# State-space mixer, cross-attention and gated feed-forward layer, each followed by normalisation

A Trainium2 kernel in raw Bass, and a series of changes to it. Each change is traced through the code, then its result is given.

The kernel handles 8 batches of 128 tokens with 512 features. Its first part projects tokens tile by tile, applies a four-tap convolution and SiLU, builds decay matrices from scanned time steps, and adds the normalised output products of 8 groups into `acc`. Its second part runs attention over 32 chunks: the tensor engine forms scores in PSUM, the vector engine masks them and takes maxima, the scalar engine computes exponentials, and the tensor engine turns these. Its last part is a gated feed-forward network in two halves of four batches, whose down-projection is added to `acc`, normalised and written out. Each engine runs its own instruction stream, and between engines counted semaphores alone order accesses to shared SBUF buffers and PSUM banks.

## The inputs

The reference program's inputs, by name, type and shape:

~~~text
x: float32 [8, 128, 512]
ctx_1024: float32 [8, 128, 128]
mask_SxS2_ff0: float32 [128, 128]
L0_attn_in_proj_w: float32 [18560, 512]
L0_attn_conv_w: float32 [10240, 1, 4]
L0_attn_conv_b: float32 [10240]
L0_attn_dt_bias: float32 [128]
L0_attn_A_log: float32 [128]
L0_attn_D: float32 [128]
L0_attn_norm_w: float32 [8192]
L0_attn_out_proj_w: float32 [512, 8192]
L0_ffn_W_gate: float16 [1792, 512]
L0_ffn_W_up: float16 [1792, 512]
L0_ffn_W_down: float16 [512, 1792]
~~~

## The kernel

This version passes the check below. Parts that the changes do not touch are left out, as marked.

~~~python
from contextlib import ExitStack
import numpy as np
import concourse.bass as bass
from concourse import mybir
F32 = mybir.dt.float32
F32R = mybir.dt.float32r
F16 = mybir.dt.float16
BF16 = mybir.dt.bfloat16
ALU = mybir.AluOpType
ACT = mybir.ActivationFunctionType
AX = mybir.AxisListType
P = 128
BATCH = 8
SEQ = 128
HID = 512
TOK = BATCH * SEQ
KD = HID // P
HALF = 512
HB = HALF // SEQ
HEADS = 128
HD = 64
GROUPS = 8
TILES = HEADS * HD // P
TPG = TILES // GROUPS
TPH = 4
TAPS = 4
EPS = 1e-5
NEVER = -3.0e38
WARM = 14
GATE0, HS0, B0, C0, DT0 = 0, TILES, 2 * TILES, 2 * TILES + GROUPS, 2 * TILES + 2 * GROUPS
PER = TPG + 1
STEPS = GROUPS * PER
def holds_bc(s):
    return s % PER == 0
def tile_at(s):
    return s - s // PER - 1
def conv_at(s):
    return 2 * s + 2 * ((s + PER - 1) // PER)
KV = 8
REP = 4
AD = 16
FF = 1792
MT = FF // P
CHUNKS = BATCH * KD
VW = 32
X2_STEPS = (25, 27, 29, 31)
FAR = 3.0e38
def build(nc, x_nat, x_t, w_in, conv_w, conv_b, dt_bias, a_log, d_skip, norm_w, w_out, ctx_nat, ctx_t, attn_mask,
          w_gate, w_up, w_down, out):
    cum_dram = nc.dram_tensor("cum_scratch", [HEADS + 2, 2, HALF], F32).ap()
    ctx = ExitStack()
    with ctx:
        def sem(name):
            return ctx.enter_context(nc.semaphore(name))
        def sb(name, shape, dt, stack=ctx):
            return stack.enter_context(nc.sbuf_tensor(name, shape, dt))
        def bank(name):
            return ctx.enter_context(nc.psum_tensor(name, [P, HALF], F32))
# ... lines 59 to 67 left out
        def sb2(name, shape, dt):
            return sb(name, shape, dt, s2)
# ... lines 70 to 103 left out
        def sb3(name, shape, dt):
            return sb(name, shape, dt, s3)
# ... lines 106 to 119 left out
        q_t = [sb3(f"q_t{i}", [P, KD, SEQ], F32) for i in range(2)]
        k_bd = [k_bd0, sb3("k_bd1", [P, REP, SEQ], F32)]
        pvs = [sb3(f"pvs{i}", [P, HALF], F32) for i in range(2)]
        att = sb3("att", [P, 2, 256], F32)
        rec = sb3("rec", [P, 2, REP, REP, 1], F32)
        neg_max = sb3("neg_max", [P, 3, 2 * REP], F32)
        half_stats = sb3("half_stats", [P, 2, 6], F32)
        stats = [sb3(f"stats{i}", [P, BATCH, 6], F32) for i in range(3)]
        mv = [sb3(f"mv{i}", [P, BATCH, 2], F32) for i in range(3)]
        rstd = [sb3(f"rstd{i}", [P, BATCH], F32) for i in range(3)]
        pr2 = sb3("pr2", [P, 2 * REP, SEQ], F32)
        pr_t2 = sb3("pr_t2", [P, 2, HALF], F32)
        sb3("fill_w", [P, 752], F32)
# ... lines 133 to 142 left out
        S = {n: sem(n) for n in (
# ... lines 144 to 159 left out
        W_IN = [S["w_in0"], S["w_in1"]]
        BC_IN = [S["bc_in0"], S["bc_in1"]]
        WO_IN = [S["wo_in0"], S["wo_in1"]]
        WD_IN = [S["wd_in0"], S["wd_in1"]]
        Y_ST = [S["y_st0"], S["y_st1"]]
        XT_IN = [S[f"xt_in{k}"] for k in range(KD)]
        def need(eng, semaphore, value):
            if value > 0:
                eng.wait_ge(semaphore, value)
        def wait_alone(eng, semaphore, value):
            eng.wait_ge(semaphore, value)
            eng.sem_inc(S["passed"], 1)
        def half(ap, h):
            return ap[:, h * HB:(h + 1) * HB, :]
        def flat(ap):
            return ap.rearrange("p b s -> p (b s)")
        x_raw = g_acc[:, :, :].rearrange("p (k h) s -> p k (h s)", k=KD)
        dt_v, dt_u, dt_w, dt_l = (x_raw[:, k, :] for k in range(KD))
        def mm3(eng, ps, whi, wlo, xhi, xlo, k, n):
            eng.matmul(ps, whi, xhi, start=(k == 0), stop=False)
            eng.matmul(ps, whi, xlo, start=False, stop=False)
            return eng.matmul(ps, wlo, xhi, start=False, stop=(k == n - 1))
        def project(eng, ps, slot, sub, h, ks=range(KD)):
            t0, t1 = h * HALF, (h + 1) * HALF
            for k in ks:
                ins = mm3(eng, ps[:, :], w_hi[slot][:, sub, k, :], w_lo[slot][:, sub, k, :],
                          x_hi[:, k, t0:t1], x_lo[:, k, t0:t1], k, KD)
            return ins
        def tap_ap(ps, h, j):
            src = ps[:, :].rearrange("p (b s) -> p b s", s=SEQ)[:, :, 0:SEQ - j]
            return src, conv[h][:, :, j:SEQ]
        S_PS = (ps_hs, ps_dec)
        LAST_PS = ps_hs + ps_gate + ps_dec + ps_gate
        PV_PS = ps_y[0]
        BACK_PS = ps_y[1]
# ... lines 195 to 197 left out
            def w_tile(dst, e):
                return sp.dma_start(dst, w_in[e])
# ... lines 200 to 206 left out
            def cum_load(t, bh):
                src = cum_dram[2 * t:2 * t + 2, bh, :].unsqueeze(0).broadcast_to([P, 2, HALF])
                sp.dma_start(cum_bc[bh][:, :, :], src).then_inc(BC_IN[bh], 16)
# ... lines 210 to 275 left out
        def _(pool):
# ... lines 277 to 282 left out
            def w_lo_part(slot, subs):
                return gp.tensor_tensor(w_lo[slot][:, subs], w_raw[slot][:, subs],
                                        w_hi[slot][:, subs].bitcast(F32), ALU.subtract)
            def split(s):
                slot = s % 2
                wait_alone(pool, W_IN[slot], 32 * (s // 2) + 32)
                if s >= 2:
                    pool.wait_ge(S["gate_ps"], 2 * s - 2)
                gp.tensor_copy(w_hi[slot][:, :], w_raw[slot][:, :]).then_inc(S["w_hi_ok"], 1)
                pool.wait_ge(S["w_hi_ok"], s + 1)
                w_lo_part(slot, slice(0, 2)).then_inc(S["w_lo_ok"], 1)
            def keep_causal(t, bh):
                wait_alone(pool, BC_IN[bh], 16 * t + 16)
                part = cum_bc[bh][:, :, :].rearrange("p e (b s) -> p (e b) s", s=SEQ)
                gp.affine_select(out=part, in_=part, compare_op=ALU.is_ge, fill=NEVER, base=0,
                                 pattern=[[0, 2 * HB], [1, SEQ]], channel_multiplier=-1).then_inc(S["causal"], 1)
# ... lines 299 to 305 left out
            def add_square(t, bh):
                wait_alone(pool, S["sq_ok"], 2 * t + bh + 1)
                part = sq_acc[:, bh * HALF:(bh + 1) * HALF]
                if t % TPG == 0:
                    if t:
                        wait_alone(pool, S["ss_ps"], t // TPG)
                    gp.tensor_copy(part, sq_tmp[:, bh, :]).then_inc(S["sq_add"], 1)
                else:
                    pool.wait_ge(S["sq_add"], 2 * t + bh - 1)
                    gp.tensor_tensor(part, part, sq_tmp[:, bh, :], ALU.add).then_inc(S["sq_add"], 1)
            pool.wait_ge(S["ones_ok"], 1)
            gp.tensor_copy(ones_r[:, :], ones[:, :]).then_inc(S["ones_r_ok"], 1)
# ... lines 318 to 326 left out
            pool.wait_ge(S["wdt_hi"], 1)
            w_lo_part(1, slice(0, 1)).then_inc(S["wdt_lo"], 1)
            pool.wait_ge(S["w_lo_ok"], 1)
            pool.wait_ge(S["ps_dt"], 2)
            split(1)
            pool.wait_ge(S["a_exp"], 1)
            gp.tensor_scalar(a_col[:, :], a_col[:, :], -1.0, None, ALU.mult).then_inc(S["dt_pool"], 1)
            pool.wait_ge(S["dt_dve"], 2)
            pool.wait_ge(S["dt_act"], 6)
            gp.tensor_tensor(dt_l, dt_l, dt_u, ALU.subtract).then_inc(S["dt_pool"], 1)
            pool.wait_ge(S["dt_pool"], 2)
            gp.tensor_tensor(dt_v, dt_v, dt_l, ALU.add).then_inc(S["dt_pool"], 1)
            pool.wait_ge(S["dt_pool"], 3)
            gp.tensor_scalar(dt_v, dt_v, 100.0, 0.0, ALU.min, ALU.max).then_inc(S["dt_pool"], 1)
            pool.wait_ge(S["dt_pool"], 4)
            gp.tensor_tensor(dt_u, dt_v, a_col[:, 0:1].broadcast_to([P, TOK]), ALU.mult).then_inc(S["dt_pool"], 1)
            pool.wait_ge(S["dt_dve"], 2 + BATCH)
            split(2)
            for bh in range(2):
                keep_causal(0, bh)
                differences(0, bh)
            split(3)
            for s in range(STEPS):
# ... lines 350 to 366 left out
                if j == 0 and t:
                    wait_alone(pool, S["o_ps"], BATCH * (t // TPH))
                wait_alone(pool, S["wo_sc_ok"], t + 1)
                gp.tensor_copy(wo_hi[:, j, :], wo_sc[:, t % 2, :]).then_inc(S["wo_hi_ok"], 1)
                pool.wait_ge(S["wo_hi_ok"], t + 1)
                gp.tensor_tensor(wo_lo[:, j, :], wo_sc[:, t % 2, :], wo_hi[:, j, :].bitcast(F32),
                                 ALU.subtract).then_inc(S["wo_lo_ok"], 1)
            pool.wait_ge(S["gate_ps"], 2 * STEPS)
            gp.memset(v_ext[:, :, :, :], 0.0).then_inc(S["v_zero"], 1)
# ... lines 376 to 382 left out
            pool.wait_ge(S["kbd_m"], 2)
            gp.tensor_tensor(kbd_mask[:, 0, :], kbd_mask[:, 0, :], kbd_mask[:, 1, :], ALU.add).then_inc(S["kbd_m"], 1)
            pool.wait_ge(S["v_zero"], 1)
            gp.memset(v_ext[:, :, :, AD:AD + 1], 1.0).then_inc(S["v_ones"], 1)
# ... lines 387 to 392 left out
            def powers(stage, cols):
                pool.wait_ge(S[f"mv{stage}"], cols.stop)
                gp.tensor_scalar(rstd[stage - 1][:, cols], mv[stage - 1][:, cols, 1], EPS, None, ALU.add)\
                    .then_inc(S[f"eps{stage}"], 1)
                pool.wait_ge(S[f"eps{stage}"], 1 + (cols.stop == BATCH))
                gp.tensor_tensor(rstd[stage - 1][:, cols], rstd[stage - 1][:, cols], minus_half[:, cols], ALU.pow)\
                    .then_inc(S[f"pow{stage}"], 1)
            for i in range(CHUNKS):
                need(pool, S["s_ps"], 2 * i - 2)
                gp.tensor_tensor(k_bd[i % 2][:, :, :],
                                 k_rep[:, i // KD, i % KD, :].unsqueeze(1).broadcast_to([P, REP, SEQ]),
                                 kbd_mask[:, 0, :].unsqueeze(2).broadcast_to([P, REP, SEQ]),
                                 ALU.mult).then_inc(S["kbd_ok"], 1)
                if i == 4:
                    powers(1, slice(2, HB))
                if i == 9:
                    powers(1, slice(HB, BATCH))
                if i == 25:
                    powers(2, slice(0, HB))
            pool.wait_ge(S["acc_ok"], BATCH * GROUPS)
            pool.wait_ge(S["o_ps"], 2 * BATCH * GROUPS)
            for m in range(MT):
                wait_alone(pool, WD_IN[m % 2], 16 * (m // 2) + 16)
                gp.tensor_copy(wd_sb[:, m, :], wd_raw[:, m % 2, :]).then_inc(S["wd_ok"], 1)
            powers(2, slice(HB, BATCH))
        @block.scalar
        def _(act):
            sc = nc.scalar
            act.wait_ge(S["wdt_in"], 16)
            sc.activation(w_hi[1][:, 0], w_raw[1][:, 0], ACT.Copy).then_inc(S["wdt_hi"], 1)
            for k in range(KD):
                act.wait_ge(XT_IN[k], 16)
                sc.activation(x_hi[:, k, :], x_raw[:, k, :], ACT.Copy).then_inc(S["x_hi_ok"], 1)
            act.wait_ge(W_IN[0], 32)
            sc.activation(w_hi[0][:, :], w_raw[0][:, :], ACT.Copy).then_inc(S["w_hi_ok"], 1)
            act.wait_ge(S["par_in"], 16 * 7)
            sc.activation(a_col[:, :], a_col[:, :], ACT.Exp).then_inc(S["a_exp"], 1)
            act.wait_ge(S["x_lo_ok"], KD)
            for h in range(2):
                act.wait_ge(S["ps_dt"], h + 1)
                sc.activation(dt_u[:, h * HALF:(h + 1) * HALF], ps_y[h][:, :], ACT.Abs, bias=dtb_col[:, :])\
                    .then_inc(S["dt_act"], 1)
            act.wait_ge(S["dt_act"], 2)
            sc.activation(dt_u, dt_u, ACT.Exp, scale=-1.0).then_inc(S["dt_act"], 1)
            for h in range(2):
                sc.activation(dt_v[:, h * HALF:(h + 1) * HALF], ps_y[h][:, :], ACT.Relu, bias=dtb_col[:, :])\
                    .then_inc(S["dt_act"], 1)
            def conv_channels(s, sub):
                if holds_bc(s):
                    return TILES + (0, GROUPS)[sub] + s // PER
                return tile_at(s)
            def first_tap(s, sub, h):
# ... lines 445 to 451 left out
                sc.activation(flat(conv[h][:, :, :]), (ps_hs, ps_gate)[sub][h][:, :], ACT.Identity,
                              bias=cbias[:, at:at + 1], scale=cw[:, at, TAPS - 1:TAPS]).then_inc(S["c_ok"], 1)
            def slot_free(s, h):
                if s < 2:
# ... lines 456 to 460 left out
            def silu(s, sub, h):
                c = conv_at(s) + 2 * sub + h
                slot_free(s, h)
                act.wait_ge(S["tap"], 3 * c + 3)
                sc.activation(half((hs, sg)[sub][s % 2], h), conv[h][:, :, :], ACT.Silu).then_inc(S["silu_ok"], 1)
            def gate(s, h):
                slot_free(s, h)
                act.wait_ge(S["gate_ps"], 2 * s + h + 1)
                sc.activation(flat(half(sg[s % 2], h)), ps_gate[h][:, :], ACT.Silu).then_inc(S["sg_ok"], 1)
            def decay(t, q):
                bh, e = q // 2, q % 2
# ... lines 472 to 483 left out
            def root_group(g):
                act.wait_ge(S["rstd_v"], g + 1)
                sc.activation(rstd_g[:, :], rstd_g[:, :], ACT.Sqrt).then_inc(S["rstd_root"], 1)
# ... lines 487 to 495 left out
            def scale_out(t):
                act.wait_ge(WO_IN[t % 2], 16 * (t // 2) + 16)
                need(act, S["wo_lo_ok"], t - 1)
                sc.activation(wo_sc[:, t % 2, :], wo_raw[:, t % 2, :], ACT.Copy, scale=nw[:, t:t + 1])\
                    .then_inc(S["wo_sc_ok"], 1)
# ... lines 501 to 564 left out
            def root(stage, n, cols):
                act.wait_ge(S[f"var{stage}"], n + 1)
                part = rstd[stage - 1][:, cols]
                sc.activation(part, part, ACT.Sqrt).then_inc(S[f"root{stage}"], 1)
            def keep_queries(b):
                act.wait_ge(S["q_ps"], b + 1)
                need(act, S["s_ps"], 2 * KD * (b - 1))
                sc.activation(q_t[b % 2][:, :, :].rearrange("p k s -> p (k s)"), PV_PS[:, :], ACT.Copy,
                              scale=-AD ** -0.5).then_inc(S["q_sb"], 1)
            def exponentials(i, par):
                act.wait_ge(S["s_max"], 2 * i + par + 1)
                for r in range(REP):
                    n = par * REP + r
                    e = sc.activation(pr[i % 3][:, n, :], pr[i % 3][:, n, :], ACT.Exp, scale=-1.0,
                                      bias=neg_max[:, i % 3, n:n + 1])
                e.then_inc(S["p_exp"], 1)
            def keep_turned(i):
                act.wait_ge(S["pt_ps"], 2 * i + 1)
                need(act, S["pv_ps"], 2 * (i - 3) + 2)
                sc.activation(pr_t[i % 3][:, 0, :], ps_gate[0][:, :], ACT.Copy).then_inc(S["pt_a"], 1)
            def keep_values(n):
                act.wait_ge(S["pv_ps"], 4 * n + 4)
                need(act, S["back_ps"], n - 1)
                sc.activation(pvs[n % 2][:, :], PV_PS[:, :], ACT.Copy).then_inc(S["pvs_ok"], 1)
            def x2_high(b, ps):
                act.wait_ge(S["x2_tr"], b + 1)
                sc.activation(x2_hi[:, :, b * SEQ:(b + 1) * SEQ], ps[:, :].rearrange("p (k s) -> p k s", k=KD),
                              ACT.Copy).then_inc(S["x2_hi_ok"], 1)
            root(1, 0, slice(0, 2))
            keep_queries(0)
            sc.activation(rstd[2][:, 0:1], ones[:, 0:1], ACT.Exp).then_inc(S["exp_table"], 1)
            act.wait_ge(S["g_ok"], 2 * TILES)
            for i in range(1, CHUNKS + 3):
                if 0 <= i - 3 < CHUNKS:
                    keep_turned(i - 3)
                if i % KD == 1 and 1 < i // KD + 1 < BATCH:
                    keep_queries(i // KD + 1)
                if i - 1 < CHUNKS:
                    exponentials(i - 1, 0)
                if i in X2_STEPS:
                    x2_high(X2_STEPS.index(i), BACK_PS)
                if i % 2 == 0 and i >= 6:
                    keep_values((i - 6) // 2)
                if i - 1 < CHUNKS:
                    exponentials(i - 1, 1)
                if i == 1:
                    keep_queries(1)
            def hidden(hf, m):
                i = hf * MT + m
                act.wait_ge(S["gate4_ps"], i + 1)
                need(act, S["h_ok"], i - 1)
                sc.activation(sil[:, i % 2, :], ps_hs[i % 2][:, :], ACT.Silu).then_inc(S["sil_ok"], 1)
                act.wait_ge(S["h_ok"], i + 1)
                sc.activation(h_hi[:, m, :], h_f[:, i % 2, :], ACT.Copy).then_inc(S["h_hi_ok"], 1)
            for hf in range(2):
                for m in range(MT):
# ... lines 621 to 628 left out
        def _(dve):
# ... lines 630 to 637 left out
            def taps(s, sub, h):
                c = conv_at(s) + 2 * sub + h
                at = TILES + (0, GROUPS)[sub] + s // PER if holds_bc(s) else tile_at(s)
                dve.wait_ge(S["c_ok"], c + 1)
                for n in range(1, TAPS):
                    src, dst = tap_ap((ps_hs, ps_gate)[sub][h], h, n)
                    if n > 1:
                        dve.wait_ge(S["tap"], 3 * c + n - 1)
                    v.scalar_tensor_tensor(out=dst, in0=src, scalar=cw[:, at, TAPS - 1 - n:TAPS - n], in1=dst,
                                           op0=ALU.mult, op1=ALU.add).then_inc(S["tap"], 1)
            def keep_cb(g, bh):
                dve.wait_ge(S["cb_ps"], 2 * g + bh + 1)
                need(dve, S["m_ok"], 4 * TPG * g)
                v.tensor_copy(flat(half(cb, bh)), ps_dec[bh][:, :]).then_inc(S["cb_sb"], 1)
            def add_group(g, b):
                need(dve, S["acc_ok"], BATCH * (g - 1) + b + 1)
                v.scalar_tensor_tensor(out=acc[:, b, :], in0=g_acc[:, b, :], scalar=rstd_g[:, b:b + 1],
                                       in1=acc[:, b, :], op0=ALU.mult, op1=ALU.add).then_inc(S["acc_ok"], 1)
            def invert_group(g):
                dve.wait_ge(S["rstd_root"], g + 1)
                v.reciprocal(rstd_g[:, :], rstd_g[:, :]).then_inc(S["rstd_inv"], 1)
                dve.wait_ge(S["rstd_inv"], g + 1)
            def scale_dt(t, r):
# ... lines 661 to 663 left out
                v.tensor_tensor(
                    half(xdt, r).rearrange("p b (e d) -> p b e d", e=2),
                    ps_gate[r][:, :].rearrange("p (b e d) -> p b e d", b=HB, e=2),
                    half(dt_tok, r)[:, :, 2 * t:2 * t + 2].unsqueeze(3).broadcast_to([P, HB, 2, HD]),
                    ALU.mult).then_inc(S["xdt_ok"], 1)
            def decay(t, q):
                dve.wait_ge(S["exp_ok"], 4 * t + q + 1)
                v.tensor_tensor(flat(m_sb[:, q]), ps_dec[q % 2][:, :], flat(half(cb, q // 2)), ALU.mult)\
                    .then_inc(S["m_ok"], 1)
            def combine(t, bh):
# ... lines 674 to 676 left out
                v.scalar_tensor_tensor(out=y, in0=flat(half(hs[slot], bh)), scalar=d_col[:, t:t + 1], in1=y,
                                       op0=ALU.mult, op1=ALU.add).then_inc(S["t_ok"], 1)
                dve.wait_ge(S["t_ok"], 2 * t + bh + 1)
                dve.wait_ge(S["sg_ok"], 2 * t + bh + 1)
                v.tensor_tensor(y, y, flat(half(sg[slot], bh)), ALU.mult).then_inc(S["g_ok"], 1)
            def g_low(t, bh):
                dve.wait_ge(S["g_hi_ok"], 2 * t + bh + 1)
                dve.wait_ge(S["sq_ok"], 2 * t + bh + 1)
                cols = slice(bh * HALF, (bh + 1) * HALF)
                v.tensor_tensor(g_lo[:, t % TPH, cols], ps_y[bh][:, :], g_hi[:, t % TPH, cols].bitcast(F32),
                                ALU.subtract).then_inc(S["g_lo_ok"], 1)
            dve.wait_ge(S["dt_act"], 3)
            v.tensor_scalar(dt_w, dt_u, 1.0, None, ALU.add).then_inc(S["dt_dve"], 1)
            dve.wait_ge(S["dt_dve"], 1)
            v.scalar_tensor_tensor(out=dt_u, in0=dt_w, scalar=-1.0, in1=dt_u, op0=ALU.add, op1=ALU.subtract)\
                .then_inc(S["dt_dve"], 1)
            taps(0, 0, 0)
            taps(0, 0, 1)
            taps(0, 1, 0)
            taps(0, 1, 1)
            dve.wait_ge(S["dt_pool"], 5)
            dve.wait_ge(S["ones_ok"], 1)
            for b in range(BATCH):
                s0, s1 = b * SEQ, (b + 1) * SEQ
                v.tensor_tensor_scan(dt_w[:, s0:s1], ones[:, :], dt_u[:, s0:s1], 0.0, ALU.mult, ALU.add)\
                    .then_inc(S["dt_dve"], 1)
            dve.wait_ge(S["x_in"], 16)
            def group_variance(g):
# ... lines 705 to 711 left out
                v.tensor_scalar(rstd_g[:, :], rstd_g[:, :], 1.0 / (TPG * P), EPS, ALU.mult, ALU.add)\
                    .then_inc(S["rstd_v"], 1)
            def keep_products(t):
                first = t % TPG < TPH
# ... lines 716 to 718 left out
                for b in range(BATCH):
# ... lines 720 to 726 left out
                    if first:
                        v.tensor_copy(g_acc[:, b, :], ps).then_inc(S["gacc_ok"], 1)
                    else:
                        v.tensor_tensor(g_acc[:, b, :], g_acc[:, b, :], ps, ALU.add).then_inc(S["gacc_ok"], 1)
            for s in range(STEPS):
                more = s + 1 < STEPS
# ... lines 733 to 792 left out
            def row_stats(stage, b):
                v.bn_stats(stats[stage - 1][:, b, :], acc[:, b, :]).then_inc(S[f"st{stage}"], 1)
                dve.wait_ge(S[f"st{stage}"], b + 1)
                v.bn_aggr(mv[stage - 1][:, b, :], stats[stage - 1][:, b, :]).then_inc(S[f"mv{stage}"], 1)
            def variances(stage, n, cols):
                dve.wait_ge(S[f"mv{stage}"], cols.stop)
                v.tensor_scalar(rstd[stage - 1][:, cols], mv[stage - 1][:, cols, 1], EPS, None, ALU.add)\
                    .then_inc(S[f"var{stage}"], 1)
            def inverses(stage, n, cols):
                dve.wait_ge(S[f"root{stage}"], n + 1)
                v.reciprocal(rstd[stage - 1][:, cols], rstd[stage - 1][:, cols]).then_inc(S[f"inv{stage}"], 1)
                dve.wait_ge(S[f"inv{stage}"], n + 1)
            def normed(stage, b, dst):
                return v.tensor_scalar(dst, acc[:, b, :], mv[stage - 1][:, b, 0:1], rstd[stage - 1][:, b:b + 1],
                                       ALU.subtract, ALU.mult)
# ... lines 808 to 811 left out
            def first_part(b):
                add_group(GROUPS - 1, b)
            def second_part(b):
                dve.wait_ge(S["o_ps"], BATCH * (2 * GROUPS - 1) + b + 1)
                dve.wait_ge(S["acc_ok"], BATCH * (GROUPS - 1) + b + 1)
                v.scalar_tensor_tensor(out=acc[:, b, :], in0=LAST_PS[b][:, :], scalar=rstd_g[:, b:b + 1],
                                       in1=acc[:, b, :], op0=ALU.mult, op1=ALU.add).then_inc(S["gacc_ok"], 1)
            def first_stats(b):
                dve.wait_ge(S["gacc_ok"], BATCH * (2 * GROUPS - 1) + b + 1)
                row_stats(1, b)
            dve.wait_ge(S["m3_in"], 16)
            v.tensor_scalar(mask_sb[:, :], mask_sb[:, :], -1.0, None, ALU.mult).then_inc(S["m3_neg"], 1)
            for b in range(BATCH):
                cols = slice(b % HB * SEQ, (b % HB + 1) * SEQ)
                if b % HB == 0:
                    dve.wait_ge(S["ss_half"], b // HB + 1)
                v.tensor_tensor_reduce(out=sq_tmp[:, b // HB, cols], in0=ps_dec[b // HB][:, cols], in1=ident[:, :],
                                       scale=1.0, scalar=0.0, op0=ALU.mult, op1=ALU.add,
                                       accum_out=rstd_g[:, b:b + 1]).then_inc(S["ss_diag"], 1)
            dve.wait_ge(S["ss_diag"], BATCH * GROUPS)
            v.tensor_scalar(rstd_g[:, :], rstd_g[:, :], 1.0 / (TPG * P), EPS, ALU.mult, ALU.add)\
                .then_inc(S["rstd_v"], 1)
            dve.wait_ge(S["gacc_ok"], BATCH * (2 * GROUPS - 1))
            invert_group(GROUPS - 1)
            for b in range(2):
# ... lines 837 to 842 left out
            inverses(1, 0, first_two)
            normed(1, 0, acc[:, 0, :]).then_inc(S["x1_ok"], 1)
            for b in range(3, 5):
                first_part(b)
                second_part(b)
            normed(1, 1, acc[:, 1, :]).then_inc(S["x1_ok"], 1)
            first_part(5)
            second_part(5)
            first_part(6)
            dve.wait_ge(S["m3_neg"], 1)
            dve.wait_ge(S["silu_ok"], conv_at(STEPS - 1) + 2)
            dve.wait_ge(S["tr_ok"], 2 * TILES)
            def masked(i, par):
                dve.wait_ge(S["s_ps"], 2 * i + par + 1)
                need(dve, S["pt_ps"], 2 * (i - 3) + par + 1)
                for r in range(REP):
                    n = par * REP + r
                    last = v.tensor_tensor_reduce(
                        out=pr[i % 3][:, n, :], in0=S_PS[i % 2][par][:, r * SEQ:(r + 1) * SEQ], in1=mask_sb[:, :],
                        scale=1.0, scalar=FAR, op0=ALU.add, op1=ALU.min, accum_out=neg_max[:, i % 3, n:n + 1])
                last.then_inc(S["s_max"], 1)
            def keep_turned(i):
                dve.wait_ge(S["pt_ps"], 2 * i + 2)
                need(dve, S["pv_ps"], 2 * (i - 3) + 2)
                v.tensor_copy(pr_t[i % 3][:, 1, :], ps_gate[1][:, :]).then_inc(S["pt_v"], 1)
            def attended(b, o):
                n = 2 * b + o
# ... lines 870 to 874 left out
                v.tensor_tensor(att[:, o, :].rearrange("p (j r d) -> p r j d", r=REP, d=AD), heads[:, :, :, 0:AD],
                                rec[:, o].broadcast_to([P, REP, REP, AD]), ALU.mult).then_inc(S["att_ok"], 1)
                dve.wait_ge(S["att_ok"], n + 1)
                cols = slice(o * 256, (o + 1) * 256)
                v.tensor_tensor(acc[:, b, cols], acc[:, b, cols], att[:, o, :], ALU.add).then_inc(S["xa_ok"], 1)
            def batch_done(b):
                attended(b, 1)
                dve.wait_ge(S["xa_ok"], 2 * b + 2)
                row_stats(2, b)
            def x2_low(b, ps):
                dve.wait_ge(S["x2_hi_ok"], b + 1)
                cols = slice(b * SEQ, (b + 1) * SEQ)
                v.tensor_tensor(x2_lo[:, :, cols], ps[:, :].rearrange("p (k s) -> p k s", k=KD), x2_hi[:, :, cols],
                                ALU.subtract).then_inc(S["x2_lo_ok"], 1)
            for i in range(CHUNKS + 3):
                if i >= 3:
                    keep_turned(i - 3)
                if i < CHUNKS:
                    masked(i, 0)
                    if i == 0:
                        second_part(6)
                        first_part(7)
                    masked(i, 1)
                    if i == 0:
                        second_part(7)
                    if i in X2_STEPS:
                        x2_low(X2_STEPS.index(i), BACK_PS)
                if i + 2 < BATCH:
                    first_stats(i + 2)
                if i % 2 == 0 and i >= 8:
                    n = (i - 8) // 2
                    if n % 2:
                        batch_done(n // 2)
                    else:
                        attended(n // 2, 0)
                if (i + 1) % KD == 0 and (i + 1) // KD + 1 < BATCH:
                    b = (i + 1) // KD + 1
                    dve.wait_ge(S["pow1"], 1 + b // HB)
                    normed(1, b, acc[:, b, :]).then_inc(S["x1_ok"], 1)
                if i == 23:
                    dve.wait_ge(S["pow2"], 1)
                if i + 2 in X2_STEPS:
                    b = X2_STEPS.index(i + 2)
                    normed(2, b, acc[:, b, :]).then_inc(S["x2_ok"], 1)
            dve.wait_ge(S["kbd_ok"], CHUNKS)
            dve.wait_ge(S["o_ps"], 2 * BATCH * GROUPS)
            dve.wait_ge(S["wo_lo_ok"], TILES)
            for hf in range(2):
                for m in range(MT):
# ... lines 924 to 942 left out
                    if m in (4, 5):
                        for b in range(2 * m - 4, 2 * m - 2):
                            normed(2, b, acc[:, b, :]).then_inc(S["x2_ok"], 1)
                    if 6 <= m < 6 + HB:
                        x2_low(m - 6 + HB, ps_gate[m % 2])
                for n in range(hf * HB, hf * HB + HB):
                    dve.wait_ge(S["dn_ps"], n + 1)
                    dve.wait_ge(S["x2_ok"], n + 1)
                    if n == BATCH - 1:
                        for c in range(2):
                            cols = slice(c * HID // 2, (c + 1) * HID // 2)
                            dve.wait_ge(S["dn_ps"], n + c + 1)
                            v.tensor_tensor(acc[:, n, cols], acc[:, n, cols], ps_gate[c][:, cols], ALU.add)\
                                .then_inc(S["r_ok"], 1)
                            dve.wait_ge(S["r_ok"], n + c + 1)
                            v.bn_stats(half_stats[:, c, :], acc[:, n, cols]).then_inc(S["st3"], 1)
                        dve.wait_ge(S["st3"], n + 2)
                        v.bn_aggr(mv[2][:, n, :], half_stats[:, :, :]).then_inc(S["mv3"], 1)
                    else:
                        v.tensor_tensor(acc[:, n, :], acc[:, n, :], ps_y[n % 2][:, :], ALU.add).then_inc(S["r_ok"], 1)
                        dve.wait_ge(S["r_ok"], n + 1)
                        row_stats(3, n)
                    variances(3, n, slice(n, n + 1))
                    inverses(3, n, slice(n, n + 1))
                    need(dve, Y_ST[n % 2], 16 * (n // 2))
                    normed(3, n, y_out[:, n % 2, :]).then_inc(S["y_ok"], 1)
        @block.tensor
        def _(pe):
            def heads(s, h):
                project(pe, ps_hs[h], s % 2, 0, h).then_inc(S["hs_ps"], 1)
            def gates(s, h):
                project(pe, ps_gate[h], s % 2, 1, h).then_inc(S["gate_ps"], 1)
            def free_hs(s):
                pe.wait_ge(S["tap"], 3 if s == 0 else 3 * conv_at(s) + 6)
            def free_gate(s, h):
                if holds_bc(s):
                    pe.wait_ge(S["tap"], 3 * (conv_at(s) + 2 + h) + 3)
                elif h == 0:
                    pe.wait_ge(S["xdt_ok"], 2 * tile_at(s) + 2)
            def cb_products(s):
                g = s // PER
                for bh in range(2):
                    pe.wait_ge(S["silu_ok"], conv_at(s) + 2 + bh + 1)
                    need(pe, S["m_ok"], 4 * TPG * g)
                    for b in range(bh * HB, (bh + 1) * HB):
                        mm = pe.matmul(ps_dec[bh][:, (b % HB) * SEQ:(b % HB + 1) * SEQ], hs[s % 2][:, b, :],
                                       sg[s % 2][:, b, :], start=True, stop=True)
                    mm.then_inc(S["cb_ps"], 1)
            def turn_all(src, done):
                for h in range(2):
                    for b in range(HB):
                        at = (h * HB + b) * SEQ
                        mm = pe.transpose(ps_y[h][:, b * P:(b + 1) * P], src[:, at:at + SEQ], ident[:, :])
                    mm.then_inc(S[done], 1)
            def transposes(s):
                t = tile_at(s)
# ... lines 999 to 1020 left out
            def out_products(b, j, ps):
                cols = slice(b * SEQ, (b + 1) * SEQ)
                pe.matmul(ps, g_hi[:, j, cols], wo_hi[:, j, :], start=(j == 0), stop=False)
                pe.matmul(ps, g_hi[:, j, cols], wo_lo[:, j, :], start=False, stop=False)
                return pe.matmul(ps, g_lo[:, j, cols], wo_hi[:, j, :], start=False, stop=(j == TPH - 1))
# ... lines 1026 to 1067 left out
            def last_products(batches, ns):
                for b in batches:
                    for n in ns:
                        mm = out_products(b, n, LAST_PS[b][:, :])
                        if n == TPH - 1:
                            mm.then_inc(S["o_ps"], 1)
            def earlier_squares(t):
                pe.wait_ge(S["sq_add"], 2 * t)
                pe.wait_ge(S["m_ok"], 4 * t + 4)
                for h in range(2):
                    pe.matmul(ps_dec[h][:, :], ones[:, :], sq_acc[:, h * HALF:(h + 1) * HALF], start=True, stop=False)
            def last_squares(t):
                for h in range(2):
                    pe.wait_ge(S["sq_ok"], 2 * t + h + 1)
                    pe.matmul(ps_dec[h][:, :], ones[:, :], sq_tmp[:, h, :], start=False, stop=True)\
                        .then_inc(S["ss_half"], 1)
# ... lines 1084 to 1141 left out
            pe.wait_ge(S["g_lo_ok"], 2 * t + 1)
            last_products((0,), (2, 3))
            last_products((1,), (2, 3))
            last_products((2, 3), (2, 3))
            pe.wait_ge(S["g_lo_ok"], 2 * t + 2)
            pe.wait_ge(S["ss_diag"], BATCH * GROUPS)
            last_products((4,), range(TPH))
            def turn_queries(b):
                pe.wait_ge(S["x1_ok"], b + 1)
                need(pe, S["q_sb"], b)
                need(pe, S["pvs_ok"], 2 * b - 4)
                for k in range(KD):
                    mm = pe.transpose(PV_PS[:, k * P:(k + 1) * P], acc[:, b, k * P:(k + 1) * P], ident[:, :])
                mm.then_inc(S["q_ps"], 1)
            def scores(i):
                b, c = i // KD, i % KD
                pe.wait_ge(S["q_sb"], b + 1)
                pe.wait_ge(S["kbd_ok"], i + 1)
                need(pe, S["s_max"], 2 * (i - 2) + 2)
                for par in range(2):
                    rows = slice(64 * par, 64 * par + 64)
                    pe.matmul(S_PS[i % 2][par][:, :], q_t[b % 2][rows, c, :],
                              k_bd[i % 2][rows, :, :].rearrange("p r t -> p (r t)"), start=True, stop=True)\
                        .then_inc(S["s_ps"], 1)
            def turn_probs(i):
                for par in range(2):
                    pe.wait_ge(S["p_exp"], 2 * i + par + 1)
                    need(pe, S[("pt_a", "pt_v")[par]], i)
                    for r in range(REP):
                        mm = pe.transpose(ps_gate[par][:, r * SEQ:(r + 1) * SEQ], pr[i % 3][:, par * REP + r, :],
                                          ident[:, :])
                    mm.then_inc(S["pt_ps"], 1)
            def values(n):
                need(pe, S["pvs_ok"], n)
                if n % 2 == 0:
                    pe.wait_ge(S["q_sb"], min(n // 2 + 3, BATCH))
                pe.wait_ge(S["pt_a"], 2 * n + 2)
                pe.wait_ge(S["pt_v"], 2 * n + 2)
                b = n // 2
                for j in range(KD):
                    i = 2 * n + j // 2
                    pe.matmul(PV_PS[VW * j:VW * (j + 1), :], v_ext[:, b, KD * (n % 2) + j, :], pr_t[i % 3][:, j % 2, :],
                              start=True, stop=True).then_inc(S["pv_ps"], 1)
            def turn_values(n):
                pe.wait_ge(S["pvs_ok"], n + 1)
                i = 2 * n + 6
                if i + 1 in X2_STEPS:
                    pe.wait_ge(S["x2_hi_ok"], X2_STEPS.index(i + 1) + 1)
                    pe.wait_ge(S["x2_lo_ok"], X2_STEPS.index(i + 1) + 1)
                else:
                    need(pe, S["att_ok"], n)
                for r in range(REP):
                    mm = pe.transpose(BACK_PS[:, r * SEQ:(r + 1) * SEQ], pvs[n % 2][:, r * SEQ:(r + 1) * SEQ], ident[:, :])
                mm.then_inc(S["back_ps"], 1)
            def turn_x2(b, ps):
                pe.wait_ge(S["x2_ok"], b + 1)
                for k in range(KD):
                    mm = pe.transpose(ps[:, k * P:(k + 1) * P], acc[:, b, k * P:(k + 1) * P], ident[:, :])
                mm.then_inc(S["x2_tr"], 1)
            def hidden_part(hf, m, w, ps, done):
                i = hf * MT + m
                need(pe, S["h_ok"], i - 1)
                for k in range(KD):
                    for part, x2 in enumerate((x2_hi, x2_lo)):
                        mm = pe.matmul(ps[i % 2][:, :], w[:, m, k * P:(k + 1) * P],
                                       x2[:, k, hf * HALF:(hf + 1) * HALF],
                                       start=(k == 0 and part == 0), stop=(k == KD - 1 and part == 1))
                mm.then_inc(S[done], 1)
            kept = BATCH * (2 * GROUPS - 1)
            turn_queries(0)
            last_products((5,), range(TPH))
            pe.wait_ge(S["gacc_ok"], kept + 2)
            scores(0)
            pe.wait_ge(S["gacc_ok"], kept + 3)
            last_products((6,), range(TPH))
            pe.wait_ge(S["gacc_ok"], kept + 4)
            last_products((7,), range(TPH))
            pe.wait_ge(S["v_ok"], 1)
            pe.wait_ge(S["gacc_ok"], kept + 6)
            for i in range(CHUNKS):
                if i == 2:
                    pe.wait_ge(S["gacc_ok"], kept + BATCH)
                if i + 1 < CHUNKS:
                    scores(i + 1)
# ... lines 1226 to 1233 left out
                if i + 1 in X2_STEPS:
                    pe.wait_ge(S["att_ok"], (i - 8) // 2 + 1)
                    turn_x2(X2_STEPS.index(i + 1), BACK_PS)
            def hidden(hf, m):
                hidden_part(hf, m, wg_sb, ps_hs, "gate4_ps")
                hidden_part(hf, m, wu_sb, ps_dec, "up4_ps")
# ... lines 1240 to 1254 left out
            for hf in range(2):
                if hf:
                    pe.wait_ge(S["x2_lo_ok"], BATCH)
                for m in range(3 * (1 - hf), MT):
                    hidden(hf, m)
                    if hf == 0 and 6 <= m < 6 + HB:
# ... lines 1261 to 1264 left out
                        turn_x2(m - 6 + HB, ps_gate[m % 2])
                pe.wait_ge(S["wd_ok"], MT)
                for b in range(HB):
                    n = hf * HB + b
                    if n == 0:
                        pe.wait_ge(S["pvs_ok"], 2 * BATCH)
                    if n == 1:
                        pe.wait_ge(S["att_ok"], 2 * BATCH)
                    need(pe, S["r_ok"], n - 1)
                    if n == BATCH - 1:
                        for c in range(2):
                            cols = slice(c * HID // 2, (c + 1) * HID // 2)
                            for m in range(MT):
                                for part, hh in enumerate((h_hi, h_lo)):
                                    mm = pe.matmul(ps_gate[c][:, cols], hh[:, m, b * SEQ:(b + 1) * SEQ],
                                                   wd_sb[:, m, cols],
                                                   start=(m == 0 and part == 0), stop=(m == MT - 1 and part == 1))
                            mm.then_inc(S["dn_ps"], 1)
                        continue
                    for m in range(MT):
                        if b == 0:
                            pe.wait_ge(S["h_lo_ok"], hf * MT + m + 1)
                        for part, hh in enumerate((h_hi, h_lo)):
                            mm = pe.matmul(ps_y[b % 2][:, :], hh[:, m, b * SEQ:(b + 1) * SEQ], wd_sb[:, m, :],
                                           start=(m == 0 and part == 0), stop=(m == MT - 1 and part == 1))
                    mm.then_inc(S["dn_ps"], 1)
def kernel(x, ctx_1024, mask_SxS2_ff0, L0_attn_in_proj_w, L0_attn_conv_w, L0_attn_conv_b, L0_attn_dt_bias, L0_attn_A_log,
           L0_attn_D, L0_attn_norm_w, L0_attn_out_proj_w, L0_ffn_W_gate, L0_ffn_W_up, L0_ffn_W_down):
    import concourse.bacc as bacc
    from concourse.bass_utils import run_bass_kernel_spmd
    def lay(a):
        return np.ascontiguousarray(a)
# ... lines 1297 to 1317 left out
    args = [nc.dram_tensor(name, a.shape, mybir.dt.from_np(a.dtype), kind="ExternalInput").ap()
            for name, a in arrays.items()]
    out = nc.dram_tensor("out", [BATCH, SEQ, HID], F32, kind="ExternalOutput").ap()
# ... lines 1321 to 1324 left out
~~~

## The check

Each version is built for the chip and then run in the instruction-level simulator with its race detector on. The run must end, and the outputs must be finite and agree with the reference within bounds. A version can fail by a data race (a PSUM bank conflict among them), a semaphore race, a deadlock, NaN or inf, wrong values, a read of memory that it has not written, or a refusal by the build. The simulator fills memory that was never written with NaN and refuses most reads of bytes that still belong to an earlier tile.

## Change 1, to the kernel above

~~~diff
--- before.py
+++ after.py
@@ -952,7 +952,7 @@
                         for c in range(2):
                             cols = slice(c * HID // 2, (c + 1) * HID // 2)
                             dve.wait_ge(S["dn_ps"], n + c + 1)
-                            v.tensor_tensor(acc[:, n, cols], acc[:, n, cols], ps_gate[c][:, cols], ALU.add)\
+                            v.tensor_tensor(acc[:, n, cols], acc[:, n, cols], ps_y[n % 2][:, cols], ALU.add)\
                                 .then_inc(S["r_ok"], 1)
                             dve.wait_ge(S["r_ok"], n + c + 1)
                             v.bn_stats(half_stats[:, c, :], acc[:, n, cols]).then_inc(S["st3"], 1)
~~~

The vector engine's two half-width adds for the last batch take their PSUM operand from ps_y[n % 2] instead of ps_gate[c], and the matmuls stay as they were. Two things are to be checked: whether ps_y[1] holds the last batch's down-projection when dn_ps releases these adds, and whether no tensor-engine write to ps_y[1] can overlap them.

The down-projection fills `ps_y[b % 2]` for every batch except the last. Batch 5 has `b` = 1 and goes to `ps_y[1]`; batch 6 has `b` = 2 and goes to `ps_y[0]`. For batch 7 the branch `n == BATCH - 1` writes `ps_gate[c][:, cols]` and then meets `continue`, so it never touches `ps_y`. Its two halves raise `dn_ps` to 8 and 9, which are the counts that the vector adds wait for. When they are released, `ps_y[1]` still holds the down-projection of batch 5.

Batch 5's matmuls raised `dn_ps` to 6, and matmuls complete in program order, so `dn_ps` at 8 means that they are long finished. No printed write to `ps_y[1]` follows them. The only other user of that sum, the add of batch 5, ran earlier on the vector engine itself. The two adds therefore meet no tensor-engine write.

They add batch 5's result to `acc[:, 7, :]`, while the sums in the two `ps_gate` banks are never read. Batch 7 is normalised from that mixture, and its output is wrong.

Verdict: it gives wrong values.

Result: the version gave wrong values.

~~~text
output 0 (8, 128, 512): relative error 2.520e-01 (under 2e-2 is asked for); farthest at (7, 65, 297): -1.1837434768676758 for 2.0910415649414062
~~~

## Change 2, to the kernel above

~~~diff
--- before.py
+++ after.py
@@ -403,11 +403,11 @@
                                  k_rep[:, i // KD, i % KD, :].unsqueeze(1).broadcast_to([P, REP, SEQ]),
                                  kbd_mask[:, 0, :].unsqueeze(2).broadcast_to([P, REP, SEQ]),
                                  ALU.mult).then_inc(S["kbd_ok"], 1)
-                if i == 4:
+                if i == 3:
                     powers(1, slice(2, HB))
-                if i == 9:
+                if i == 7:
                     powers(1, slice(HB, BATCH))
-                if i == 25:
+                if i == 24:
                     powers(2, slice(0, HB))
             pool.wait_ge(S["acc_ok"], BATCH * GROUPS)
             pool.wait_ge(S["o_ps"], 2 * BATCH * GROUPS)
@@ -435,7 +435,7 @@
             act.wait_ge(S["dt_act"], 2)
             sc.activation(dt_u, dt_u, ACT.Exp, scale=-1.0).then_inc(S["dt_act"], 1)
             for h in range(2):
-                sc.activation(dt_v[:, h * HALF:(h + 1) * HALF], ps_y[h][:, :], ACT.Relu, bias=dtb_col[:, :])\
+                sc.activation(dt_v[:, h * HALF:(h + 1) * HALF], ps_y[h][:, :], ACT.Identity, bias=dtb_col[:, :])\
                     .then_inc(S["dt_act"], 1)
             def conv_channels(s, sub):
                 if holds_bc(s):
@@ -569,7 +569,7 @@
             def keep_queries(b):
                 act.wait_ge(S["q_ps"], b + 1)
                 need(act, S["s_ps"], 2 * KD * (b - 1))
-                sc.activation(q_t[b % 2][:, :, :].rearrange("p k s -> p (k s)"), PV_PS[:, :], ACT.Copy,
+                sc.activation(q_t[b % 2][:, :, :].rearrange("p k s -> p (k s)"), BACK_PS[:, :], ACT.Copy,
                               scale=-AD ** -0.5).then_inc(S["q_sb"], 1)
             def exponentials(i, par):
                 act.wait_ge(S["s_max"], 2 * i + par + 1)
~~~

Three powers calls move to earlier chunks, the activation filling dt_v becomes Identity instead of Relu, and keep_queries copies from BACK_PS instead of PV_PS. Two things are to be checked: whether dt_v holds the term that the softplus sum needs when the pool adds dt_l to it, and whether keep_queries reads the bank that turn_queries writes.

The softplus sum takes max(v, 0) from `dt_v` and the term built on exp(-|v|) from `dt_l`. With `ACT.Identity`, `dt_v` holds v itself. For v = -1 the sum is -1 + 0.313, which the min/max step turns into 0 in place of 0.313. That is a fault of values, and values are compared only after the run has ended.

`turn_queries` writes `PV_PS`, which is `ps_y[0]`. `keep_queries` now reads `BACK_PS`, `ps_y[1]`, where `turn_values` puts what `attended` consumes, so the queries are wrong too. `keep_queries(3)` stands in scalar iteration 9 and waits for `s_ps` 16 and `q_ps` 4. Behind `q_ps` 4, `turn_queries(3)` waits for `x1_ok` 4, `q_sb` 3 and `pvs_ok` 2. `x1_ok` 4 comes from vector iteration 7. `attended(0, 0)` reads `ps_y[1]` in vector iteration 8, and its `att_ok` is in none of these waits.

The scalar and the vector read of one bank are unordered, and two reads by different engines also collide. The run stops at this bank conflict, before values are compared.

Verdict: it fails with a data race.

Result: the version failed with a data race.

~~~text
PsumBankConflict: PSUM bank conflict (core 0): Activation READ(ps_y1) and the earlier DVE READ(ps_y1) both use PSUM bank 7, partitions 0-31, and nothing orders them: the earlier instruction is DVE instruction #1790 and engine Activation is only synchronized with DVE instructions through #1772. Two engines may not access one 2048-byte PSUM bank within the same 32-partition quadrant at the same time, reads included and whether or not their bytes overlap (here partitions 0-127 on DVE and 0-127 on Activation): the bank is one single-ported RAM per partition and the hardware does not arbitrate. On trn2 the NEFF runs to completion and NRT reports TRAINIUM_NC_ERROR_TYPE_PSUM_COLLISION (NRT_EXEC_COMPLETED_WITH_ERR, code 1004), a colliding read can return corrupted data and a colliding Activation or DVE write is mostly dropped; measured for every pairing of a PE write, an Activation read or write and a DVE read or write in one block, clean across quadrants and across banks. Order the two with a semaphore wait, or put them on different banks. (neuron-cc's scheduler fences such pairs, in a pass concourse does not run; Tile serializes the accesses to each PSUM bank.)
[cut]
~~~

## Change 3, to the kernel above

~~~diff
--- before.py
+++ after.py
@@ -597,18 +597,16 @@
             for i in range(1, CHUNKS + 3):
                 if 0 <= i - 3 < CHUNKS:
                     keep_turned(i - 3)
-                if i % KD == 1 and 1 < i // KD + 1 < BATCH:
-                    keep_queries(i // KD + 1)
                 if i - 1 < CHUNKS:
                     exponentials(i - 1, 0)
-                if i in X2_STEPS:
-                    x2_high(X2_STEPS.index(i), BACK_PS)
+                if i % KD == 1 and i // KD + 1 < BATCH:
+                    keep_queries(i // KD + 1)
                 if i % 2 == 0 and i >= 6:
                     keep_values((i - 6) // 2)
                 if i - 1 < CHUNKS:
                     exponentials(i - 1, 1)
-                if i == 1:
-                    keep_queries(1)
+                if i in X2_STEPS:
+                    x2_high(X2_STEPS.index(i), BACK_PS)
             def hidden(hf, m):
                 i = hf * MT + m
                 act.wait_ge(S["gate4_ps"], i + 1)
@@ -691,10 +689,22 @@
             v.scalar_tensor_tensor(out=dt_u, in0=dt_w, scalar=-1.0, in1=dt_u, op0=ALU.add, op1=ALU.subtract)\
                 .then_inc(S["dt_dve"], 1)
             taps(0, 0, 0)
+            dve.wait_ge(S["dt_dve"], 2)
+            dve.wait_ge(S["dt_act"], 6)
+            v.tensor_tensor(dt_l, dt_l, dt_u, ALU.subtract).then_inc(S["dt_dve"], 1)
+            dve.wait_ge(S["dt_dve"], 3)
+            v.scalar_tensor_tensor(out=dt_v, in0=dt_v, scalar=0.0, in1=dt_l, op0=ALU.max, op1=ALU.add)\
+                .then_inc(S["dt_dve"], 1)
+            dve.wait_ge(S["dt_dve"], 4)
+            v.tensor_scalar(dt_v, dt_v, 100.0, 0.0, ALU.min, ALU.max).then_inc(S["dt_dve"], 1)
             taps(0, 0, 1)
             taps(0, 1, 0)
             taps(0, 1, 1)
-            dve.wait_ge(S["dt_pool"], 5)
+            dve.wait_ge(S["a_exp"], 1)
+            v.tensor_scalar(a_col[:, :], a_col[:, :], -1.0, None, ALU.mult).then_inc(S["dt_dve"], 1)
+            dve.wait_ge(S["dt_dve"], 6)
+            v.tensor_scalar(dt_u, dt_v, a_col[:, 0:1], None, ALU.mult).then_inc(S["dt_dve"], 1)
+            dve.wait_ge(S["dt_dve"], 7)
             dve.wait_ge(S["ones_ok"], 1)
             for b in range(BATCH):
                 s0, s1 = b * SEQ, (b + 1) * SEQ
~~~

The scalar engine's attention loop runs x2_high and, except for batch 1, keep_queries later, and the vector engine gains instructions computing dt_l, dt_v, a_col and dt_u, with its dt_pool wait removed. Two things are to be checked: whether every wait on dt_dve still counts the instructions it is meant to cover, and whether each of those buffers is updated once per step, in order, across the pool and vector blocks.

Ahead of the scans `dt_dve` now rises seven times: for `dt_w`, `dt_u`, `dt_l`, `dt_v` twice, `a_col` and `dt_u`. The vector engine's own waits at 2, 3, 4, 6 and 7 each cover the instruction they need. The eight scans then take the count from 7 to 15. The pool's `pool.wait_ge(S["dt_dve"], 2 + BATCH)` still asks for 10, so it passes after the third scan and no longer covers all eight.

The pool block keeps every one of its steps. `gp.tensor_tensor(dt_l, dt_l, dt_u, ALU.subtract)` runs behind `dt_dve` 2 and `dt_act` 6, and the new `v.tensor_tensor(dt_l, dt_l, dt_u, ALU.subtract)` runs behind the same two counts. Both read and write `dt_l`, a quarter of `g_acc`. The pool does not wait for the vector's increment to 3, and the vector engine no longer waits for `dt_pool`.

The pool's read of `dt_l` is unordered against the vector's write, which is a data race. `dt_v`, `a_col` and `dt_u` are also updated by both engines, but `dt_l` comes first among the vector engine's added steps.

Verdict: it fails with a data race.

Result: the version failed with a data race.

~~~text
RaceCondition: Single-core race (core 0)
READ(g_acc) without proper synchronization with prior op WRITE(g_acc) which is DVE instruction #11, but this READ is only synchronized with DVE instructions through #7.
Prior Instruction I-6541 : DVE TensorTensor wait:S[dt_act]>=6 out=[dt.float32@g_acc_set+3072:[[4096, 128], [1, 1024]]] in=[dt.float32@g_acc_set+3072:[[4096, 128], [1, 1024]], dt.float32@g_acc_set+1024:[[4096, 128], [1, 1024]]] op=AluOpType.subtract  update:S[dt_dve]++1
Current Instruction I-751 :  PL TensorTensor wait:S[dt_act]>=6 out=[dt.float32@g_acc_set+3072:[[4096, 128], [1, 1024]]] in=[dt.float32@g_acc_set+3072:[[4096, 128], [1, 1024]], dt.float32@g_acc_set+1024:[[4096, 128], [1, 1024]]] op=AluOpType.subtract  update:S[dt_pool]++1
~~~
